# Reworked tensor-engine schedule of the expert-block loop, with output accumulators sharing the gate banks, hoisted waits, preloaded slot registers and re-spaced weight conversions

A Trainium2 kernel in raw Bass for eight cores, reviewed for correctness before it was run.

## The reference

~~~python
import numpy as np
import jax
import jax.numpy as jnp
def _softmax(x, axis=-1):
    return jax.nn.softmax(x, axis=axis)
def _gelu(x):
    return jax.nn.gelu(x, approximate=True)
def _silu(x):
    return jax.nn.silu(x)
def _sigmoid(x):
    return jax.nn.sigmoid(x)
def _layernorm(x, axis=-1, eps=1e-5):
    m = jnp.mean(x, axis=axis, keepdims=True)
    v = jnp.var(x, axis=axis, keepdims=True)
    return (x - m) / jnp.sqrt(v + eps)
def _scatter_add(tgt, idx, src, axis=0):
    return tgt.at[idx].add(src)
def _segment_sum(src, seg, n):
    return jax.ops.segment_sum(src, seg, n)
kernel_name = 'mk_seq_preln_d1_jaxref_2048_ef5930'
def setup_inputs(seed: int = 0):
    np.random.seed(seed)
    _w = jnp.asarray
    def _L0_attn_setup():
        import jax, jax.numpy as jnp
        import numpy as np
        B, L, D = (4, 4096, 2048)
        EPS = 1e-05
        W_SCALE = 0.02
        def _hgrn_forward(x, Wi, Wf, Wg, g_norm_weight, Wo):
            i = jnp.einsum('bld,ed->ble', x, Wi)
            f = jnp.einsum('bld,ed->ble', x, Wf)
            gate = jax.nn.sigmoid(f)
            i_in = jax.nn.silu(i) * (1.0 - gate)
            def combine(c1, c2):
                a1, b1 = c1
                a2, b2 = c2
                return (a1 * a2, a2 * b1 + b2)
            _, o = jax.lax.associative_scan(combine, (gate, i_in), axis=1)
            g = jnp.einsum('bld,ed->ble', x, Wg)
            rms = jax.lax.rsqrt(jnp.mean(jnp.square(g), axis=-1, keepdims=True) + EPS)
            out = g * rms * g_norm_weight * (o * jax.nn.sigmoid(o))
            return jnp.einsum('ble,de->bld', out, Wo)
        key = jax.random.key(seed)
        kx, ki, kf, kg, ko = jax.random.split(key, 5)
        return {'hidden_states': jax.random.normal(kx, (B, L, D), dtype=jnp.float32), 'Wi': jax.random.normal(ki, (D, D), dtype=jnp.float32) * W_SCALE, 'Wf': jax.random.normal(kf, (D, D), dtype=jnp.float32) * W_SCALE, 'Wg': jax.random.normal(kg, (D, D), dtype=jnp.float32) * W_SCALE, 'g_norm_weight': jnp.ones((D,), dtype=jnp.float32), 'Wo': jax.random.normal(ko, (D, D), dtype=jnp.float32) * W_SCALE}
    _L0_attn_in = _L0_attn_setup()
    def _L0_ffn_setup():
        import jax, jax.numpy as jnp
        import numpy as np
        N_EXPERTS = 8
        TOP_K = 2
        D_MODEL = 2048
        D_FF = 1024
        BATCH, SEQ = (2, 2048)
        def _trunc_normal(key, shape, fan_in):
            std = jnp.sqrt(1.0 / 3.0) / jnp.sqrt(float(fan_in))
            return jax.random.truncated_normal(key, -2.0, 2.0, shape, dtype=jnp.float32) * std
        key = jax.random.key(seed)
        kx, kr, k1, k2, k3 = jax.random.split(key, 5)
        x = jax.random.normal(kx, (BATCH, SEQ, D_MODEL), dtype=jnp.float32)
        router_w = jax.random.uniform(kr, (N_EXPERTS, D_MODEL), dtype=jnp.float32, minval=-1.0, maxval=1.0) / jnp.sqrt(float(D_MODEL))
        w1 = _trunc_normal(k1, (N_EXPERTS, D_MODEL, D_FF), D_MODEL)
        w2 = _trunc_normal(k2, (N_EXPERTS, D_MODEL, D_FF), D_MODEL)
        w3 = _trunc_normal(k3, (N_EXPERTS, D_FF, D_MODEL), D_FF)
        return {'x': x, 'router_w': router_w, 'w1': w1, 'w2': w2, 'w3': w3}
    _L0_ffn_in = _L0_ffn_setup()
    _d = {
        "L0_attn_hidden_states": _L0_attn_in["hidden_states"],
        "L0_attn_Wi": _L0_attn_in["Wi"],
        "L0_attn_Wf": _L0_attn_in["Wf"],
        "L0_attn_Wg": _L0_attn_in["Wg"],
        "L0_attn_g_norm_weight": _L0_attn_in["g_norm_weight"],
        "L0_attn_Wo": _L0_attn_in["Wo"],
        "L0_ffn_router_w": _L0_ffn_in["router_w"],
        "L0_ffn_w1": _L0_ffn_in["w1"],
        "L0_ffn_w2": _L0_ffn_in["w2"],
        "L0_ffn_w3": _L0_ffn_in["w3"],
    }
    _x0 = _d["L0_attn_hidden_states"]
    _d["L0_attn_hidden_states"] = jax.random.normal(jax.random.fold_in(jax.random.key(seed), 1), (8, 2048, 2048), dtype=_x0.dtype)
    del _x0
    return _d
def reference(L0_attn_hidden_states, L0_attn_Wi, L0_attn_Wf, L0_attn_Wg, L0_attn_g_norm_weight, L0_attn_Wo, L0_ffn_router_w, L0_ffn_w1, L0_ffn_w2, L0_ffn_w3):
    def _L0_attn_ref(hidden_states, Wi, Wf, Wg, g_norm_weight, Wo):
        import jax, jax.numpy as jnp
        import numpy as np
        B, L, D = (4, 4096, 2048)
        EPS = 1e-05
        W_SCALE = 0.02
        def _hgrn_forward(x, Wi, Wf, Wg, g_norm_weight, Wo):
            i = jnp.einsum('bld,ed->ble', x, Wi)
            f = jnp.einsum('bld,ed->ble', x, Wf)
            gate = jax.nn.sigmoid(f)
            i_in = jax.nn.silu(i) * (1.0 - gate)
            def combine(c1, c2):
                a1, b1 = c1
                a2, b2 = c2
                return (a1 * a2, a2 * b1 + b2)
            _, o = jax.lax.associative_scan(combine, (gate, i_in), axis=1)
            g = jnp.einsum('bld,ed->ble', x, Wg)
            rms = jax.lax.rsqrt(jnp.mean(jnp.square(g), axis=-1, keepdims=True) + EPS)
            out = g * rms * g_norm_weight * (o * jax.nn.sigmoid(o))
            return jnp.einsum('ble,de->bld', out, Wo)
        return _hgrn_forward(hidden_states, Wi, Wf, Wg, g_norm_weight, Wo)
    def _L0_ffn_ref(x, router_w, w1, w2, w3):
        import jax, jax.numpy as jnp
        import numpy as np
        N_EXPERTS = 8
        TOP_K = 2
        D_MODEL = 2048
        D_FF = 1024
        BATCH, SEQ = (2, 2048)
        def _trunc_normal(key, shape, fan_in):
            std = jnp.sqrt(1.0 / 3.0) / jnp.sqrt(float(fan_in))
            return jax.random.truncated_normal(key, -2.0, 2.0, shape, dtype=jnp.float32) * std
        B, S, D = x.shape
        xf = x.reshape(-1, D)
        n_tokens = xf.shape[0]
        logits = xf @ router_w.T
        topk_vals, topk_idx = jax.lax.top_k(logits, TOP_K)
        topk_weights = jax.nn.softmax(topk_vals, axis=-1)
        gate = jax.nn.silu(jnp.einsum('nd,edf->enf', xf, w1))
        value = jnp.einsum('nd,edf->enf', xf, w2)
        expert_out = jnp.einsum('enf,efd->end', gate * value, w3)
        tok = jnp.arange(n_tokens)[:, None]
        selected = expert_out[topk_idx, tok]
        out = jnp.sum(selected * topk_weights[..., None], axis=1)
        return out.reshape(B, S, D)
    x = L0_attn_hidden_states
    x = x + _L0_attn_ref(_layernorm(x, axis=-1), L0_attn_Wi, L0_attn_Wf, L0_attn_Wg, L0_attn_g_norm_weight, L0_attn_Wo)
    x = x + _L0_ffn_ref(_layernorm(x, axis=-1), L0_ffn_router_w, L0_ffn_w1, L0_ffn_w2, L0_ffn_w3)
    return x
~~~

## The kernel before

This version passed the check below.

Parts that the change does not touch are left out, as marked.

~~~python
import numpy as np
import ml_dtypes
import itertools
from contextlib import ExitStack
import concourse.bass as bass
import concourse.mybir as mybir
from concourse.bass_utils import run_bass_kernel_spmd
F32 = mybir.dt.float32
BF16 = mybir.dt.bfloat16
AF = mybir.ActivationFunctionType
ALU = mybir.AluOpType
AX = mybir.AxisListType
I32 = mybir.dt.int32
U32 = mybir.dt.uint32
U8 = mybir.dt.uint8
RV = bass.RuntimeValue
L = 2048
DM = 2048
EM = 2048
FF = 1024
NEXP = 8
TL = 16
TD = 16
TEm = 16
EPS = 1e-5
NB = 39
PLACE = [4, 2, 0, 1, 3]
PAIR = 32768
UNIT = 128 * 8192
SKIP = UNIT
_CACHED = {}
CONVERTED = [6 * e + i for e in range(1, NEXP) for i in (4, 5)]
UNITS = ([(m, c) for c in range(4) for m in range(4)]
         + [(m, c) for m in range(4, 12) for c in range(4)]
         + [(m, c) for c in range(4) for m in range(12, 16)])
LAST_USE = {m: max(n for n, u in enumerate(UNITS) if u[0] == m) for m in range(16)}
NU = len(UNITS)
# ... lines 38 to 44 left out
CF_EYE, CF_SRC, CF_PL, CF_MK, CF_R = 194, 202, 205, 210, 218
CF_N = 219
# ... lines 47 to 51 left out
def _const_f():
# ... lines 53 to 62 left out
    for e in range(NEXP):
        if e < 7:
            c[e, CF_SRC] = 6 * (e + 1) + 1 if e > 0 else 0
            c[e, CF_SRC + 1] = 6 * (e + 1) + 3
            c[e, CF_SRC + 2] = 6 * (e + 1) + 5
# ... lines 68 to 71 left out
def free_operands(eng, i, which):
    for o in list(i.ins.ins) + list(i.ins.outs):
        if isinstance(o, mybir.RegisterAccessPattern) and o.reg_ap_offset:
            eng.free_register(bass.RegisterHandle(o.reg_ap_offset, which))
def build():
    nc = bass.Bass("TRN2", target_bir_lowering=False)
    xin = nc.dram_tensor("x", [L, DM], F32, kind="ExternalInput").ap()
    wfig_d = nc.dram_tensor("wfig", [3 * TEm, 128, DM], F32, kind="ExternalInput").ap()
    wo_d = nc.dram_tensor("wo4", [4, 128, 4 * DM], F32, kind="ExternalInput").ap()
    gw_d = nc.dram_tensor("gwv", [128, TEm], F32, kind="ExternalInput").ap()
    rw_d = nc.dram_tensor("rw", [128, TD * NEXP], F32, kind="ExternalInput").ap()
    wffn_d = nc.dram_tensor("wffn", [6 * NEXP, 128, 8192], F32, kind="ExternalInput").ap()
    yout = nc.dram_tensor("y", [L + 128, DM], F32, kind="ExternalOutput").ap()
    ident_dram = nc.inline_tensor(np.eye(128, dtype=ml_dtypes.bfloat16), name="identc")
    wbf = nc.dram_tensor("wbf", [6 * NEXP, 128, 8192], BF16).ap()
    xn2d = nc.dram_tensor("xn2d", [L, DM], BF16).ap()
    cbf_dram = nc.inline_tensor(_const_bf(), name="cbfc")
    cf_dram = nc.inline_tensor(_const_f(), name="cfc")
    with ExitStack() as ctx:
        sem = lambda name: ctx.enter_context(nc.semaphore(name))
# ... lines 92 to 149 left out
        s_idx = sem("slot_indices")
        s_tab = sem("block_tables")
        s_w0 = [sem(f"first_weights{i}") for i in range(4)]
        s_lr = [[sem(f"w{u + 1}_ahead{i}") for i in range(3)] for u in range(2)]
        s_lu = [[sem(f"w{u + 1}_urgent{i}") for i in range(2)] for u in range(2)]
        s_l3 = [sem(f"w3_next{i}") for i in range(2)]
        s_xg = [sem("gathered0"), sem("gathered1")]
        s_sc = [sem("scattered0"), sem("scattered1")]
        s_tx = sem("xg_transposed")
        s_te = sem("xgT_ready")
        s_gm = sem("gate_mm")
        s_vm = sem("value_mm")
        s_sg = sem("gate_silu")
        s_h = sem("h_ready")
        s_th = sem("h_transposed")
        s_the = sem("hT_ready")
        s_ym = sem("y_mm")
        s_ya = sem("y_evicted_act")
        s_yv = sem("y_evicted_dve")
        sb = lambda n_, s_, d_: ctx.enter_context(nc.sbuf_tensor(n_, s_, d_))
        ident = sb("identsb", [128, 128], BF16)
# ... lines 171 to 194 left out
        idxs = misc[:, 160:320].bitcast(U32)
        wslot = misc[:, 320:480].bitcast(F32)
        tblk = misc[0:1, 480:480 + 160 * TB_N].bitcast(I32)
        tpk = misc[0:1, 1760:1840].bitcast(I32)
        with ExitStack() as st:
            sa = lambda n_, s_, d_: st.enter_context(nc.sbuf_tensor(n_, s_, d_))
# ... lines 201 to 209 left out
        with ExitStack() as st:
            sa = lambda n_, s_, d_: st.enter_context(nc.sbuf_tensor(n_, s_, d_))
# ... lines 212 to 217 left out
        with ExitStack() as st:
            sa = lambda n_, s_, d_: st.enter_context(nc.sbuf_tensor(n_, s_, d_))
# ... lines 220 to 227 left out
        with ExitStack() as st:
            sa = lambda n_, s_, d_: st.enter_context(nc.sbuf_tensor(n_, s_, d_))
# ... lines 230 to 232 left out
            hb = sa("hb", [128, FF], BF16)
            hT = sa("hT", [128, FF], BF16)
            yb = [sa(f"y{i}", [128, DM], F32) for i in range(2)]
            sgb = sa("sgb", [128, 1024], F32)
        with ExitStack() as st:
            sa = lambda n_, s_, d_: st.enter_context(nc.sbuf_tensor(n_, s_, d_))
# ... lines 239 to 243 left out
        with ExitStack() as st:
            ps = lambda n_, s_, d_: st.enter_context(nc.psum_tensor(n_, s_, d_))
# ... lines 246 to 249 left out
        with ExitStack() as st:
            ps = lambda n_, s_, d_: st.enter_context(nc.psum_tensor(n_, s_, d_))
# ... lines 252 to 255 left out
        with ExitStack() as st:
            ps = lambda n_, s_, d_: st.enter_context(nc.psum_tensor(n_, s_, d_))
            pgt = [ps(f"pgt{i}", [128, 512], F32) for i in range(2)]
            pvl = [ps(f"pvl{i}", [128, 512], F32) for i in range(2)]
            pyq = [ps(f"pyq{i}", [128, 512], F32) for i in range(2)]
            pth = ps("pth", [128, 1024], BF16)
            ptx = ps("ptx", [128, 1024], BF16)
        xnT4 = xnT[:].rearrange("p (c k l) -> p c k l", c=4, k=16)
        wtile = lambda j: (wta if j % 12 < 8 else wtb)[:, (j % 12) % 8 * 2048:(j % 12) % 8 * 2048 + 2048]
        u_at = lambda m, c: u[:, c * 8192 + m * 512:c * 8192 + m * 512 + 512]
        block = ctx.enter_context(nc.Block())
# ... lines 267 to 294 left out
        def _(q):
# ... lines 296 to 301 left out
                if i > TL:
                    q.wait_ge(s_st2, i - TL)
                q.tensor_tensor(out=pw[:, 0:1], in0=mv[:, 2 * i + 1:2 * i + 2], in1=hf[:, 1:2],
                                op=ALU.add).then_inc(s_pw, np_.one())
                q.tensor_tensor(out=pw[:, 1:2], in0=mv[:, 2 * i:2 * i + 1], in1=hf[:, 2:3],
                                op=ALU.mult).then_inc(s_pw, np_.one())
                q.wait_ge(s_pw, np_.n)
                q.tensor_tensor(out=lnsc[:, i:i + 1], in0=pw[:, 0:1], in1=hf[:, 0:1],
                                op=ALU.pow).then_inc(s_pw, np_.one())
                q.wait_ge(s_pw, np_.n)
                q.tensor_tensor(out=lnb[:, i:i + 1], in0=pw[:, 1:2], in1=lnsc[:, i:i + 1],
                                op=ALU.mult).then_inc(done, 1)
            later = iter(CONVERTED)
            def convert(count):
                for _ in range(count):
                    n = next(later)
                    q.dma_start(out=wbf[n], in_=wffn_d[n]).then_inc(s_pre, 16)
            q.wait_ge(s_x[1], 16)
            q.wait_ge(s_hf, 3)
            for j in range(3 * TEm):
                if j == 3:
                    for t in range(4):
                        rstd(t, s_st)
                if j == 6:
                    rstd(4, s_st)
                if j == 12:
                    for t in range(5, TL):
                        rstd(t, s_st)
                        if t >= 7 and t % 2 == 1:
                            convert(1)
                if j >= 12:
                    m, w = divmod(j - 12, 3)
                    q.wait_ge((s_f, s_i, s_g)[w], LAST_USE[m] + 1)
                q.dma_start(out=wtile(j), in_=wfig_d[j]).then_inc(s_w[j % 12], 16)
                if j % 3 == 2 and j // 3 >= 8:
                    convert(2 if j // 3 == 8 else 1)
                if j == 11:
                    q.dma_start(out=rwT[:], in_=rw_d).then_inc(s_rw, 16)
            for c in range(4):
                q.wait_ge(s_g, 52 + 4 * c)
                q.dma_start(out=wot[:, c * 8192:(c + 1) * 8192], in_=wo_d[c]).then_inc(s_wo[c], 16)
            def unit_load(n, s):
                slot = 2 * PLACE[n // 2] + n % 2
                q.dma_start(out=ring[:, slot * 16384:(slot + 1) * 16384].bitcast(BF16),
                            in_=wffn_d[n]).then_inc(s, 16)
            unit_load(0, s_w0[0])
            unit_load(1, s_w0[0])
            for t in range(8):
                rstd(TL + t, s_st2)
            q.wait_ge(s_om, 32)
            unit_load(2, s_w0[1])
            unit_load(3, s_w0[1])
            for t in range(8, TL):
                rstd(TL + t, s_st2)
            q.wait_ge(s_om, 64)
            unit_load(4, s_w0[2])
            unit_load(5, s_w0[2])
            def gather(b):
                q.indirect_dma_start(out=xg[b % 2][:], out_offset=None, in_=xn2d,
                                     in_offset=bass.IndirectOffsetOnAxis(ap=idxg[:, b:b + 1], axis=0)
                                     ).then_inc(s_xg[b % 2], 16)
            def scatter(b):
                q.wait_ge(s_ya, 2 * b + 2)
                q.wait_ge(s_yv, 2 * b + 2)
                if b >= 1:
                    q.wait_ge(s_sc[(b - 1) % 2], 16 * ((b - 1) // 2 + 1))
                q.indirect_dma_start(out=yout, out_offset=bass.IndirectOffsetOnAxis(ap=idxs[:, b:b + 1], axis=0),
                                     in_=yb[b % 2][:], in_offset=None,
                                     compute_op=ALU.add).then_inc(s_sc[b % 2], 16)
            flat = [w.rearrange("u p c -> (u p c)") for w in (wffn_d, wbf)]
            def pair_load(b, col, dcol, s):
                rs = q.alloc_register(f"src_{b}_{col}")
                rd = q.alloc_register(f"dst_{b}_{col}")
                q.reg_load(rs, tblk[0:1, b * TB_N + TB_SRC + col:b * TB_N + TB_SRC + col + 1])
                q.reg_load(rd, tblk[0:1, b * TB_N + dcol:b * TB_N + dcol + 1])
                vs = RV.of_register_unchecked(rs, min_val=0, max_val=46 * UNIT)
                vd = RV.of_register_unchecked(rd, min_val=0, max_val=4 * PAIR,
# ... lines 379 to 392 left out
            gather(1)
            unit_load(6, s_w0[3])
            unit_load(7, s_w0[3])
            q.wait_ge(s_tab, 3)
            q.wait_ge(s_yd, 16)
            q.wait_ge(s_pre, 16 * len(CONVERTED))
            for b in range(NB):
                if b >= 1:
                    q.wait_ge(s_ym, 4 * b)
                if b + 2 < NB:
                    q.wait_ge(s_tx, 2 * b + 2)
                    gather(b + 2)
                if b >= 1:
                    scatter(b - 1)
                if b < NB - 1:
                    pair_load(b, 2, TB_D1, s_lu[0][b % 2])
                    pair_load(b, 3, TB_D2, s_lu[1][b % 2])
                    if b < NB - 2:
                        pair_load(b, 0, TB_D1, s_lr[0][b % 3])
                        pair_load(b, 1, TB_D2, s_lr[1][b % 3])
                    q.wait_ge(s_gm, 2 * b + 2)
                    pair_load(b, 4, TB_S, s_l3[b % 2])
            scatter(NB - 1)
            q.wait_ge(s_sc[0], 16 * ((NB + 1) // 2))
            q.wait_ge(s_sc[1], 16 * (NB // 2))
        @block.tensor
        def _(pe):
# ... lines 420 to 459 left out
            def sums(t0, t1):
# ... lines 461 to 463 left out
                i.then_inc(s_ssq, 1)
            def oproj(t, q4, es):
                for e in es:
                    i = pe.matmul(out=po[q4][:], lhsT=u_at(e, t // 4)[:, t % 4 * 128:(t % 4 + 1) * 128],
                                  rhs=wot[:, e * 2048 + q4 * 512:e * 2048 + (q4 + 1) * 512],
                                  start=(e == 0), stop=(e == 15))
                return i
# ... lines 471 to 480 left out
            def logits(t):
                pe.wait_ge(s_te2, 2 * t + 2)
                if t >= 1:
                    pe.wait_ge(s_lc, t)
                    pe.wait_ge(s_pr, t)
                else:
                    pe.wait_ge(s_u, NU)
                for k in range(TD):
# ... lines 489 to 496 left out
            def tabmm(t):
                pe.wait_ge(s_jv, 10 * t + 10)
                for c in range(2):
                    i = pe.matmul(out=pss[:], lhsT=er[:, c * 128:(c + 1) * 128], rhs=jv[:, c * 512:(c + 1) * 512],
                                  start=(t == 0 and c == 0), stop=(t == TL - 1 and c == 1))
                i.then_inc(s_td, 1)
            pe.wait_ge(s_cs, 32)
# ... lines 504 to 510 left out
            for c in range(3):
                pe.wait_ge(s_wo[c], 16)
            for q4 in range(4):
                oproj(0, q4, range(12))
            pe.wait_ge(s_wo[3], 16)
            for q4 in range(4):
                oproj(0, q4, range(12, 16)).then_inc(s_om, 1)
            pe.wait_ge(s_acc, NU)
            pe.wait_ge(s_rms, 1)
            sums(12, 16)
            pe.wait_ge(s_u, NU)
            for t in range(1, TL):
                for q4 in range(4):
                    pe.wait_ge(s_x2, 4 * (t - 1) + q4 + 1)
                    oproj(t, q4, range(16)).then_inc(s_om, 1)
                    if q4 == 0 and t >= 2:
                        posmm(t - 2)
                    if q4 == 1:
                        tr2(t - 1)
                        if t >= 3:
                            tabmm(t - 3)
                logits(t - 1)
            tabmm(TL - 3)
            posmm(TL - 2)
            tr2(TL - 1)
            logits(TL - 1)
            tabmm(TL - 2)
            posmm(TL - 1)
            tabmm(TL - 1)
            pe.wait_ge(s_pm, 2)
            for f in range(4):
                i = pe.matmul(out=plog[:, 144 + f * 40:184 + f * 40], lhsT=tabs[:, f * 128:(f + 1) * 128], rhs=perm[:],
                              start=True, stop=True)
            i.then_inc(s_fd, 1)
            pe.wait_ge(s_tt, 6)
            pe.matmul(out=pss[:, 0:400], lhsT=cbf[:, 128:256], rhs=tcol[:], start=True, stop=True).then_inc(s_tm, 1)
            def tr_x(b, h):
                if h == 0:
                    pe.wait_ge(s_xg[b % 2], 16 * (b // 2 + 1))
                if 2 * b + h >= 1:
                    pe.wait_ge(s_te, 2 * b + h)
                for k in range(8):
                    i = pe.transpose(out=ptx[:, k * 128:(k + 1) * 128],
                                     in_=xg[b % 2][:, h * 1024 + k * 128:h * 1024 + (k + 1) * 128],
                                     identity=ident[:])
                i.then_inc(s_tx, 1)
            def tr_h(b, h):
                pe.wait_ge(s_h, 2 * b + h + 1)
                for k in range(4):
                    f = h * 4 + k
                    i = pe.transpose(out=pth[:, f * 128:(f + 1) * 128], in_=hb[:, f * 128:(f + 1) * 128],
                                     identity=ident[:])
                i.then_inc(s_th, 1)
            rws = [[pe.alloc_register(f"slot_w{i}_{p}") for i in range(3)] for p in range(2)]
            rpk = pe.alloc_register("slots_packed")
            cnt = itertools.count()
            def mm(dst, lhs, r, off, start, stop):
                x = pe.alloc_register(f"addr{next(cnt)}")
                pe.reg_alu(x, r, off, ALU.add)
                vx = RV.of_register_unchecked(x, min_val=0, max_val=5 * PAIR - 1024,
                                              guaranteed_mod_val=0, out_of_modulus=1024)
                i = pe.matmul(out=dst, lhsT=lhs, rhs=ring[:, bass.ds(vx, 1024)].bitcast(BF16),
                              start=start, stop=stop)
                free_operands(pe, i, x.engine)
                pe.free_register(x)
                return i
            def up(b, pt, r, fh, ks):
                for k in ks:
                    i = mm(pt[fh][:], xgT[b % 2][:, k * 128:(k + 1) * 128], r, k * 2048 + fh * 1024,
                           k == 0, k == 15)
                return i
            def down(rw, q4, ks):
                for k in ks:
                    i = mm(pyq[q4 % 2][:], hT[:, k * 128:(k + 1) * 128], rw[2], k * 4096 + q4 * 1024,
                           k == 0, k == 7)
                return i
            def places(b):
                if b % 2 == 0:
                    pe.reg_load(rpk, tpk[0:1, b // 2:b // 2 + 1])
                for i in range(3):
                    at = 15 - 9 * (b % 2) - 3 * i
                    if at > 0:
                        pe.reg_alu(rws[b % 2][i], rpk, at, ALU.logical_shift_left)
                    else:
                        pe.reg_alu(rws[b % 2][i], rpk, -at, ALU.logical_shift_right)
                    pe.reg_alu(rws[b % 2][i], rws[b % 2][i], 7 << 15, ALU.bitwise_and)
            def gate_waits(b):
                if b == 0:
                    pe.wait_ge(s_w0[0], 32)
                    pe.wait_ge(s_w0[1], 32)
                else:
                    pe.wait_ge(s_lu[0][(b - 1) % 2], 16 * ((b - 1) // 2 + 1))
                    pe.wait_ge(s_sg, 2 * b)
                if b == 1:
                    pe.wait_ge(s_w0[3], 32)
                if b >= 2:
                    pe.wait_ge(s_lr[0][(b - 2) % 3], 16 * ((b - 2) // 3 + 1))
                pe.wait_ge(s_te, 2 * b + 2)
            tr_x(0, 0)
            tr_x(0, 1)
            pe.wait_ge(s_tab, 3)
            places(0)
            gate_waits(0)
            for b in range(NB):
                rw = rws[b % 2]
                for fh in range(2):
                    up(b, pgt, rw[0], fh, range(16)).then_inc(s_gm, 1)
                if b >= 1:
                    pe.wait_ge(s_lu[1][(b - 1) % 2], 16 * ((b - 1) // 2 + 1))
                    if b >= 2:
                        pe.wait_ge(s_lr[1][(b - 2) % 3], 16 * ((b - 2) // 3 + 1))
                    pe.wait_ge(s_h, 2 * b)
                up(b, pvl, rw[1], 0, range(16)).then_inc(s_vm, 1)
                up(b, pvl, rw[1], 1, range(8))
                if b >= 1:
                    pe.wait_ge(s_the, 2 * b)
                tr_h(b, 0)
                up(b, pvl, rw[1], 1, range(8, 16)).then_inc(s_vm, 1)
                if b + 1 < NB:
                    tr_x(b + 1, 0)
                if b >= 1:
                    pe.wait_ge(s_l3[(b - 1) % 2], 16 * ((b - 1) // 2 + 1))
                    pe.wait_ge(s_ya, 2 * b)
                    pe.wait_ge(s_yv, 2 * b)
                else:
                    pe.wait_ge(s_w0[2], 32)
                pe.wait_ge(s_the, 2 * b + 1)
                down(rw, 0, range(4))
                tr_h(b, 1)
                down(rw, 1, range(4))
                pe.wait_ge(s_the, 2 * b + 2)
                down(rw, 0, range(4, 8)).then_inc(s_ym, 1)
                down(rw, 1, range(4, 8)).then_inc(s_ym, 1)
                if b + 1 < NB:
                    tr_x(b + 1, 1)
                    places(b + 1)
                pe.wait_ge(s_ya, 2 * b + 1)
                down(rw, 2, range(8)).then_inc(s_ym, 1)
                if b + 1 < NB:
                    gate_waits(b + 1)
                pe.wait_ge(s_yv, 2 * b + 1)
                down(rw, 3, range(8)).then_inc(s_ym, 1)
        @block.vector
        def _(v):
            k = Tally()
            def rsqrt(dst, n):
                x, y, z, a = (nw[:, 16 * i:16 * i + n] for i in range(4))
                v.wait_ge(s_dv, k.n)
                v.tensor_single_scalar(out=a.bitcast(I32), in_=x.bitcast(I32), scalar=1,
                                       op=ALU.arith_shift_right).then_inc(s_dv, k.one())
                v.wait_ge(s_dv, k.n)
                v.tensor_scalar(y.bitcast(I32), a.bitcast(I32), -1, 0x5f3759df, ALU.mult, ALU.add).then_inc(s_dv, k.one())
                for i, c in enumerate((1.0, 0.25, 0.0625)):
                    v.wait_ge(s_dv, k.n)
                    v.tensor_tensor(out=a, in0=x, in1=y, op=ALU.mult).then_inc(s_dv, k.one())
                    v.wait_ge(s_dv, k.n)
                    v.scalar_tensor_tensor(out=a, in0=a, scalar=c, in1=y, op0=ALU.mult,
                                           op1=ALU.mult).then_inc(s_dv, k.one())
                    v.wait_ge(s_dv, k.n)
                    v.scalar_tensor_tensor(out=z, in0=a, scalar=-3.0, in1=y, op0=ALU.add,
                                           op1=ALU.mult).then_inc(s_dv, k.one())
                    y, z = z, y
                v.wait_ge(s_dv, k.n)
                v.tensor_scalar_mul(dst, y, -0.125).then_inc(s_dv, k.one())
                v.wait_ge(s_dv, k.n)
            def stats(src, i):
                for j in range(4):
                    v.bn_stats(out=bnst[:, j * 6:(j + 1) * 6],
                               in_=src[:, j * 512:(j + 1) * 512]).then_inc(s_dv, k.one())
                finish_stats(i)
# ... lines 681 to 701 left out
            for n, (m, c) in enumerate(UNITS):
# ... lines 703 to 714 left out
                v.tensor_tensor_scan(out=ob[p][:], data0=gate[p][:], data1=xs[p][:],
                                     initial=carry[:, m:m + 1] if c > 0 else 0.0,
                                     op0=ALU.mult, op1=ALU.subtract).then_inc(s_scan, 1)
                v.wait_ge(s_scan, n + 1)
# ... lines 719 to 730 left out
                if m == 0:
                    v.tensor_copy(out=a_c, in_=gq[p][:]).then_inc(s_acc, 1)
                else:
                    v.wait_ge(s_acc, n)
                    v.tensor_tensor(out=a_c, in0=a_c, in1=gq[p][:], op=ALU.add).then_inc(s_acc, 1)
# ... lines 736 to 763 left out
            def place(t):
# ... lines 765 to 779 left out
                v.wait_ge(s_dv, k.n)
                v.tensor_single_scalar(out=ji, in_=sli, scalar=127, op=ALU.bitwise_and).then_inc(s_dv, k.one())
                v.tensor_single_scalar(out=ri, in_=sli, scalar=7, op=ALU.arith_shift_right).then_inc(s_dv, k.one())
                v.tensor_tensor(out=wlo, in0=w2, in1=whb[:], op=ALU.subtract).then_inc(s_dv, k.one())
# ... lines 784 to 802 left out
            for t in range(TL):
# ... lines 804 to 807 left out
                v.wait_ge(s_xr[t % 3], 16 * (t // 3 + 1))
                for q4 in range(4):
                    cs = slice(q4 * 512, (q4 + 1) * 512)
                    v.wait_ge(s_om, 4 * t + q4 + 1)
                    v.scalar_tensor_tensor(out=xr[t % 3][:, cs], in0=po[q4][:], scalar=rms[:, t:t + 1],
                                           in1=xr[t % 3][:, cs], op0=ALU.mult, op1=ALU.add).then_inc(s_x2, 1)
                    v.wait_ge(s_x2, 4 * t + q4 + 1)
                    if t >= 1 and q4 == 0:
                        v.wait_ge(s_mv, TL + t)
                    v.bn_stats(out=bnst[:, q4 * 6:(q4 + 1) * 6], in_=xr[t % 3][:, cs]).then_inc(s_dv, k.one())
                    if q4 == 1 and t >= 2:
                        place(t - 2)
                finish_stats(TL + t)
# ... lines 821 to 855 left out
            v.scalar_tensor_tensor(out=tf, in0=fld(1), scalar=128.0, in1=tf, op0=ALU.mult, op1=ALU.add).then_inc(s_rt, 1)
            v.tensor_copy(out=wslot, in_=fld(2)).then_inc(s_rt, 1)
            v.wait_ge(s_rt, 11)
            v.tensor_scalar(idxg, tf, -1.0, 0.0, ALU.add, ALU.max).then_inc(s_idx, 1)
            v.scalar_tensor_tensor(out=idxs, in0=tf, scalar=-1.0, in1=pad, op0=ALU.add, op1=ALU.add).then_inc(s_idx, 1)
            v.wait_ge(s_rt, 12)
            v.tensor_tensor(out=wslot, in0=wslot, in1=fld(3), op=ALU.add).then_inc(s_idx, 1)
            e16, e2, nb1, gt1 = rsm[:, 240:256], rsm[:, 256:258], rsm[:, 258:259], rsm[:, 259:260]
            cg, cu = rsm[:, 260:262], rsm[:, 262:264]
# ... lines 865 to 898 left out
            v.tensor_copy(out=pk, in_=pss[0:1, 200:400]).then_inc(s_rt, 1)
            v.tensor_scalar(tb3[:, TB_SRC:TB_N, :], five(0, 5), float(UNIT), -float(SKIP), ALU.mult,
                            ALU.add).then_inc(s_tab, 1)
            v.tensor_single_scalar(out=tb3[:, 0:3, :], in_=five(5, 8), scalar=float(PAIR), op=ALU.mult).then_inc(s_tab, 1)
            v.wait_ge(s_rt, 24)
            v.scalar_tensor_tensor(out=pk[:, 0:40], in0=pk[:, 120:160], scalar=8.0, in1=pk[:, 0:40],
                                   op0=ALU.mult, op1=ALU.add).then_inc(s_rt, 1)
            v.wait_ge(s_rt, 25)
            v.scalar_tensor_tensor(out=pk[:, 0:40], in0=pk[:, 160:200], scalar=64.0, in1=pk[:, 0:40],
                                   op0=ALU.mult, op1=ALU.add).then_inc(s_rt, 1)
            v.wait_ge(s_rt, 26)
            pk2 = pk[:, 0:40].rearrange("p (g i) -> p i g", i=2)
            v.scalar_tensor_tensor(out=tpk, in0=pk2[:, 1, :], scalar=512.0, in1=pk2[:, 0, :],
                                   op0=ALU.mult, op1=ALU.add).then_inc(s_tab, 1)
            v.wait_ge(s_idx, 3)
            for b in range(NB):
                for h in range(2):
                    hh = slice(h * 512, h * 512 + 512)
                    v.wait_ge(s_vm, 2 * b + h + 1)
                    v.wait_ge(s_sg, 2 * b + h + 1)
                    if b >= 1:
                        v.wait_ge(s_th, 2 * (b - 1) + h + 1)
                    v.tensor_tensor(out=hb[:, hh], in0=sgb[:, hh], in1=pvl[h][:], op=ALU.mult).then_inc(s_h, 1)
                    v.wait_ge(s_th, 2 * b + h + 1)
                    if b >= 1:
                        v.wait_ge(s_ym, 4 * b)
                    v.tensor_copy(out=hT[:, hh], in_=pth[:, hh]).then_inc(s_the, 1)
                for j in range(2):
                    q4 = 2 * j + 1
                    v.wait_ge(s_ym, 4 * b + q4 + 1)
                    if b >= 2:
                        v.wait_ge(s_sc[b % 2], 16 * (b // 2))
                    v.tensor_scalar_mul(yb[b % 2][:, q4 * 512:(q4 + 1) * 512], pyq[1][:],
                                        wslot[:, b:b + 1]).then_inc(s_yv, 1)
        @block.scalar
        def _(a):
            def apply1(t):
                a.wait_ge(s_st, t + 1)
                if t >= 2:
                    a.wait_ge(s_tx1, 2 * (t - 2) + 2)
                a.activation(out=xn[t % 2][:], in_=xb[t % 4][:], func=AF.Identity, bias=lnb[:, t:t + 1],
                             scale=lnsc[:, t:t + 1]).then_inc(s_ap, 1)
            def evict0(t):
                a.wait_ge(s_tx1, 2 * t + 1)
                a.activation(out=xnT4[:, t // 4, 0:8, t % 4 * 128:(t % 4 + 1) * 128],
                             in_=pt1[0][:].rearrange("p (k l) -> p k l", k=8), func=AF.Copy).then_inc(s_te0, 1)
            apply1(0)
            apply1(1)
            for t in range(4):
                evict0(t)
                if t + 2 <= 4:
                    apply1(t + 2)
            for n in range(NU):
                p = n % 2
                a.wait_ge(s_f, n + 1)
                if n >= 2:
                    a.wait_ge(s_scan, n - 1)
                a.activation(out=gate[p][:], in_=pf[p][:], func=AF.Sigmoid).then_inc(s_sf, 1)
                a.wait_ge(s_i, n + 1)
                if n >= 2:
                    a.wait_ge(s_u, n - 1)
                a.activation(out=xs[p][:], in_=pi[p][:], func=AF.Sigmoid).then_inc(s_si, 1)
                if n + 4 < TL:
                    evict0(n + 4)
                a.wait_ge(s_g, n + 1)
                if n >= 2:
                    a.wait_ge(s_acc, n - 1)
                a.activation(out=gq[p][:], in_=pg[p][:], func=AF.Square).then_inc(s_sq, 1)
                a.wait_ge(s_scan, n + 1)
                a.activation(out=xs[p][:], in_=ob[p][:], func=AF.Sigmoid).then_inc(s_so, 1)
                if n + 5 < TL:
                    apply1(n + 5)
            def evict2(t):
                for h in range(2):
                    a.wait_ge(s_tx2, 2 * t + h + 1)
                    if t >= 2 and h == 0:
                        a.wait_ge(s_lg, t - 1)
                    a.activation(out=xn2T[t % 2][:, h * 1024:(h + 1) * 1024], in_=pt2[h][:],
                                 func=AF.Copy).then_inc(s_te2, 1)
            a.wait_ge(s_ssq, 2)
            def share(t):
                a.wait_ge(s_da, t + 1)
                a.activation(out=wab[:, 16 + t:17 + t], in_=wab[:, t:t + 1], func=AF.Sigmoid).then_inc(s_wa, 1)
            for t in range(TL):
                if t >= 2:
                    share(t - 2)
                if t >= 1:
                    evict2(t - 1)
                a.wait_ge(s_st2, t + 1)
                if t >= 2:
                    a.wait_ge(s_xd[t % 2], 16 * (t // 2))
                a.activation(out=xn2[t % 2][:], in_=xr[t % 3][:], func=AF.Identity, bias=lnb[:, 16 + t:17 + t],
                             scale=lnsc[:, 16 + t:17 + t]).then_inc(s_ap2, 1)
            share(TL - 2)
            evict2(TL - 1)
            share(TL - 1)
            a.wait_ge(s_idx, 3)
            def evict_x(b, h):
                a.wait_ge(s_tx, 2 * b + h + 1)
                a.activation(out=xgT[b % 2][:, h * 1024:(h + 1) * 1024], in_=ptx[:], func=AF.Copy).then_inc(s_te, 1)
            evict_x(0, 0)
            evict_x(0, 1)
            for b in range(NB):
                for fh in range(2):
                    a.wait_ge(s_gm, 2 * b + fh + 1)
                    if b >= 1:
                        a.wait_ge(s_h, 2 * (b - 1) + fh + 1)
                    a.activation(out=sgb[:, fh * 512:(fh + 1) * 512], in_=pgt[fh][:], func=AF.Silu).then_inc(s_sg, 1)
                if b + 1 < NB:
                    evict_x(b + 1, 0)
                for j in range(2):
                    q4 = 2 * j
                    if j == 1 and b + 1 < NB:
                        evict_x(b + 1, 1)
                    a.wait_ge(s_ym, 4 * b + q4 + 1)
                    if b >= 2:
                        a.wait_ge(s_sc[b % 2], 16 * (b // 2))
                    a.activation(out=yb[b % 2][:, q4 * 512:(q4 + 1) * 512], in_=pyq[0][:], func=AF.Copy,
                                 scale=wslot[:, b:b + 1]).then_inc(s_ya, 1)
    return nc
def _ffn_tiles(w1, w2, w3):
    up = lambda w: w.reshape(NEXP, 2, 8, 128, FF).transpose(0, 1, 3, 2, 4).reshape(NEXP, 2, 128, 8192)
    dn = lambda w: w.reshape(NEXP, 2, 4, 128, DM).transpose(0, 1, 3, 2, 4).reshape(NEXP, 2, 128, 8192)
    t = np.concatenate([up(w1), up(w2), dn(w3)], axis=1)
    return np.ascontiguousarray(t.reshape(6 * NEXP, 128, 8192))
def _fig_tiles(ws):
    t = [w.reshape(TEm, 128, TD, 128).transpose(0, 3, 2, 1) for w in ws]
    return np.ascontiguousarray(np.stack(t, axis=1).reshape(3 * TEm, 128, DM))
def kernel(L0_attn_hidden_states, L0_attn_Wi, L0_attn_Wf, L0_attn_Wg,
           L0_attn_g_norm_weight, L0_attn_Wo, L0_ffn_router_w,
           L0_ffn_w1, L0_ffn_w2, L0_ffn_w3):
    x = np.ascontiguousarray(np.asarray(L0_attn_hidden_states, dtype=np.float32))
    ws = {
        "wfig": _fig_tiles([np.asarray(w, dtype=np.float32) for w in (L0_attn_Wf, L0_attn_Wi, L0_attn_Wg)]),
        "wo4": np.ascontiguousarray(np.asarray(L0_attn_Wo, dtype=np.float32).T.reshape(4, 4, 128, DM)
                                    .transpose(0, 2, 1, 3).reshape(4, 128, 4 * DM)),
        "gwv": np.ascontiguousarray(np.asarray(L0_attn_g_norm_weight, dtype=np.float32).reshape(TEm, 128).T),
        "rw": np.ascontiguousarray(np.asarray(L0_ffn_router_w, dtype=np.float32).reshape(NEXP, TD, 128)
                                   .transpose(2, 1, 0).reshape(128, TD * NEXP)),
        "wffn": _ffn_tiles(np.asarray(L0_ffn_w1, dtype=np.float32), np.asarray(L0_ffn_w2, dtype=np.float32),
                           np.asarray(L0_ffn_w3, dtype=np.float32)),
    }
    if "nc" not in _CACHED:
        _CACHED["nc"] = build()
    nc = _CACHED["nc"]
    in_maps = [dict(ws, x=x[i]) for i in range(8)]
    res = run_bass_kernel_spmd(nc, in_maps, core_ids=list(range(8)))
# ... lines 1046 to 1048 left out
~~~

## The change

The change aims to keep the tensor engine from stalling in the 39-block expert loop. The four quarters of the down projection each get their own PSUM bank by reusing the two gate banks once the SiLU has read them. Semaphore waits move ahead of their use and sit between short runs of matmuls, and the packed slot table is read into 20 registers once instead of every second block. The 14 weight conversions are spread more evenly over the projection loads.

~~~diff
--- before.py
+++ after.py
@@ -326,16 +326,14 @@
                     rstd(4, s_st)
                 if j == 12:
                     for t in range(5, TL):
                         rstd(t, s_st)
-                        if t >= 7 and t % 2 == 1:
-                            convert(1)
                 if j >= 12:
                     m, w = divmod(j - 12, 3)
                     q.wait_ge((s_f, s_i, s_g)[w], LAST_USE[m] + 1)
                 q.dma_start(out=wtile(j), in_=wfig_d[j]).then_inc(s_w[j % 12], 16)
-                if j % 3 == 2 and j // 3 >= 8:
-                    convert(2 if j // 3 == 8 else 1)
+                if j % 3 == 2 and j // 3 >= 4:
+                    convert(2 if j // 3 in (8, 9) else 1)
                 if j == 11:
                     q.dma_start(out=rwT[:], in_=rw_d).then_inc(s_rw, 16)
             for c in range(4):
                 q.wait_ge(s_g, 52 + 4 * c)
@@ -544,12 +542,8 @@
             i.then_inc(s_fd, 1)
             pe.wait_ge(s_tt, 6)
             pe.matmul(out=pss[:, 0:400], lhsT=cbf[:, 128:256], rhs=tcol[:], start=True, stop=True).then_inc(s_tm, 1)
             def tr_x(b, h):
-                if h == 0:
-                    pe.wait_ge(s_xg[b % 2], 16 * (b // 2 + 1))
-                if 2 * b + h >= 1:
-                    pe.wait_ge(s_te, 2 * b + h)
                 for k in range(8):
                     i = pe.transpose(out=ptx[:, k * 128:(k + 1) * 128],
                                      in_=xg[b % 2][:, h * 1024 + k * 128:h * 1024 + (k + 1) * 128],
                                      identity=ident[:])
@@ -561,9 +555,9 @@
                     i = pe.transpose(out=pth[:, f * 128:(f + 1) * 128], in_=hb[:, f * 128:(f + 1) * 128],
                                      identity=ident[:])
                 i.then_inc(s_th, 1)
             rws = [[pe.alloc_register(f"slot_w{i}_{p}") for i in range(3)] for p in range(2)]
-            rpk = pe.alloc_register("slots_packed")
+            rpk = [pe.alloc_register(f"slots_packed{i}") for i in range(20)]
             cnt = itertools.count()
             def mm(dst, lhs, r, off, start, stop):
                 x = pe.alloc_register(f"addr{next(cnt)}")
                 pe.reg_alu(x, r, off, ALU.add)
@@ -580,77 +574,106 @@
                            k == 0, k == 15)
                 return i
             def down(rw, q4, ks):
                 for k in ks:
-                    i = mm(pyq[q4 % 2][:], hT[:, k * 128:(k + 1) * 128], rw[2], k * 4096 + q4 * 1024,
+                    i = mm((pyq + pgt)[q4][:], hT[:, k * 128:(k + 1) * 128], rw[2], k * 4096 + q4 * 1024,
                            k == 0, k == 7)
                 return i
-            def places(b):
-                if b % 2 == 0:
-                    pe.reg_load(rpk, tpk[0:1, b // 2:b // 2 + 1])
-                for i in range(3):
-                    at = 15 - 9 * (b % 2) - 3 * i
-                    if at > 0:
-                        pe.reg_alu(rws[b % 2][i], rpk, at, ALU.logical_shift_left)
-                    else:
-                        pe.reg_alu(rws[b % 2][i], rpk, -at, ALU.logical_shift_right)
-                    pe.reg_alu(rws[b % 2][i], rws[b % 2][i], 7 << 15, ALU.bitwise_and)
-            def gate_waits(b):
-                if b == 0:
-                    pe.wait_ge(s_w0[0], 32)
-                    pe.wait_ge(s_w0[1], 32)
+            def places(b, i):
+                at = 15 - 9 * (b % 2) - 3 * i
+                if at > 0:
+                    pe.reg_alu(rws[b % 2][i], rpk[b // 2], at, ALU.logical_shift_left)
                 else:
-                    pe.wait_ge(s_lu[0][(b - 1) % 2], 16 * ((b - 1) // 2 + 1))
-                    pe.wait_ge(s_sg, 2 * b)
-                if b == 1:
-                    pe.wait_ge(s_w0[3], 32)
-                if b >= 2:
-                    pe.wait_ge(s_lr[0][(b - 2) % 3], 16 * ((b - 2) // 3 + 1))
-                pe.wait_ge(s_te, 2 * b + 2)
+                    pe.reg_alu(rws[b % 2][i], rpk[b // 2], -at, ALU.logical_shift_right)
+                pe.reg_alu(rws[b % 2][i], rws[b % 2][i], 7 << 15, ALU.bitwise_and)
+            pe.wait_ge(s_tab, 3)
+            for i in range(20):
+                pe.reg_load(rpk[i], tpk[0:1, i:i + 1])
+            for i in range(3):
+                places(0, i)
+            pe.wait_ge(s_xg[0], 16)
             tr_x(0, 0)
+            pe.wait_ge(s_te, 1)
             tr_x(0, 1)
-            pe.wait_ge(s_tab, 3)
-            places(0)
-            gate_waits(0)
+            pe.wait_ge(s_w0[0], 32)
+            pe.wait_ge(s_w0[1], 32)
+            pe.wait_ge(s_te, 2)
             for b in range(NB):
                 rw = rws[b % 2]
-                for fh in range(2):
-                    up(b, pgt, rw[0], fh, range(16)).then_inc(s_gm, 1)
+                up(b, pgt, rw[0], 0, range(16)).then_inc(s_gm, 1)
+                if b >= 1:
+                    pe.wait_ge(s_yv, 2 * b - 1)
+                up(b, pgt, rw[0], 1, range(8))
                 if b >= 1:
                     pe.wait_ge(s_lu[1][(b - 1) % 2], 16 * ((b - 1) // 2 + 1))
-                    if b >= 2:
-                        pe.wait_ge(s_lr[1][(b - 2) % 3], 16 * ((b - 2) // 3 + 1))
+                up(b, pgt, rw[0], 1, range(8, 11))
+                if b >= 2:
+                    pe.wait_ge(s_lr[1][(b - 2) % 3], 16 * ((b - 2) // 3 + 1))
+                up(b, pgt, rw[0], 1, range(11, 14))
+                if b >= 1:
                     pe.wait_ge(s_h, 2 * b)
-                up(b, pvl, rw[1], 0, range(16)).then_inc(s_vm, 1)
-                up(b, pvl, rw[1], 1, range(8))
+                up(b, pgt, rw[0], 1, range(14, 16)).then_inc(s_gm, 1)
+                up(b, pvl, rw[1], 0, range(8))
+                if b + 1 < NB:
+                    pe.wait_ge(s_xg[(b + 1) % 2], 16 * ((b + 1) // 2 + 1))
+                up(b, pvl, rw[1], 0, range(8, 12))
                 if b >= 1:
                     pe.wait_ge(s_the, 2 * b)
+                up(b, pvl, rw[1], 0, range(12, 16)).then_inc(s_vm, 1)
+                up(b, pvl, rw[1], 1, range(2))
+                pe.wait_ge(s_sg, 2 * b + 1)
+                up(b, pvl, rw[1], 1, range(2, 5))
+                if b >= 1:
+                    pe.wait_ge(s_ya, 2 * b)
+                up(b, pvl, rw[1], 1, range(5, 8))
                 tr_h(b, 0)
-                up(b, pvl, rw[1], 1, range(8, 16)).then_inc(s_vm, 1)
+                up(b, pvl, rw[1], 1, range(8, 10))
+                if b >= 1:
+                    pe.wait_ge(s_yv, 2 * b)
+                up(b, pvl, rw[1], 1, range(10, 12))
+                pe.wait_ge(s_sg, 2 * b + 2)
+                up(b, pvl, rw[1], 1, range(12, 14))
+                if b >= 1:
+                    pe.wait_ge(s_l3[(b - 1) % 2], 16 * ((b - 1) // 2 + 1))
+                else:
+                    pe.wait_ge(s_w0[2], 32)
+                up(b, pvl, rw[1], 1, range(14, 16)).then_inc(s_vm, 1)
                 if b + 1 < NB:
                     tr_x(b + 1, 0)
-                if b >= 1:
-                    pe.wait_ge(s_l3[(b - 1) % 2], 16 * ((b - 1) // 2 + 1))
-                    pe.wait_ge(s_ya, 2 * b)
-                    pe.wait_ge(s_yv, 2 * b)
-                else:
-                    pe.wait_ge(s_w0[2], 32)
                 pe.wait_ge(s_the, 2 * b + 1)
+                down(rw, 2, range(4))
+                tr_h(b, 1)
+                down(rw, 3, range(4))
                 down(rw, 0, range(4))
-                tr_h(b, 1)
-                down(rw, 1, range(4))
+                if b + 1 < NB:
+                    pe.wait_ge(s_te, 2 * b + 3)
+                    tr_x(b + 1, 1)
+                down(rw, 1, range(2))
+                if b + 1 < NB:
+                    places(b + 1, 0)
+                down(rw, 1, range(2, 4))
                 pe.wait_ge(s_the, 2 * b + 2)
-                down(rw, 0, range(4, 8)).then_inc(s_ym, 1)
-                down(rw, 1, range(4, 8)).then_inc(s_ym, 1)
+                down(rw, 2, range(4, 8)).then_inc(s_ym, 1)
                 if b + 1 < NB:
-                    tr_x(b + 1, 1)
-                    places(b + 1)
-                pe.wait_ge(s_ya, 2 * b + 1)
-                down(rw, 2, range(8)).then_inc(s_ym, 1)
+                    places(b + 1, 1)
+                down(rw, 3, range(4, 8)).then_inc(s_ym, 1)
                 if b + 1 < NB:
-                    gate_waits(b + 1)
-                pe.wait_ge(s_yv, 2 * b + 1)
-                down(rw, 3, range(8)).then_inc(s_ym, 1)
+                    places(b + 1, 2)
+                down(rw, 0, range(4, 6))
+                if b + 1 < NB:
+                    pe.wait_ge(s_lu[0][b % 2], 16 * (b // 2 + 1))
+                down(rw, 0, range(6, 8)).then_inc(s_ym, 1)
+                if b == 0:
+                    pe.wait_ge(s_w0[3], 32)
+                if 1 <= b < NB - 1:
+                    pe.wait_ge(s_lr[0][(b - 1) % 3], 16 * ((b - 1) // 3 + 1))
+                down(rw, 1, range(4, 6))
+                if b + 1 < NB:
+                    pe.wait_ge(s_te, 2 * b + 4)
+                down(rw, 1, range(6, 7))
+                if b + 1 < NB:
+                    pe.wait_ge(s_ya, 2 * b + 1)
+                down(rw, 1, range(7, 8)).then_inc(s_ym, 1)
         @block.vector
         def _(v):
             k = Tally()
             def rsqrt(dst, n):
@@ -923,13 +946,13 @@
                     if b >= 1:
                         v.wait_ge(s_ym, 4 * b)
                     v.tensor_copy(out=hT[:, hh], in_=pth[:, hh]).then_inc(s_the, 1)
                 for j in range(2):
-                    q4 = 2 * j + 1
-                    v.wait_ge(s_ym, 4 * b + q4 + 1)
+                    q4 = 3 - 2 * j
+                    v.wait_ge(s_ym, 4 * b + 2 * j + 2)
                     if b >= 2:
                         v.wait_ge(s_sc[b % 2], 16 * (b // 2))
-                    v.tensor_scalar_mul(yb[b % 2][:, q4 * 512:(q4 + 1) * 512], pyq[1][:],
+                    v.tensor_scalar_mul(yb[b % 2][:, q4 * 512:(q4 + 1) * 512], (pgt if j == 0 else pyq)[1][:],
                                         wslot[:, b:b + 1]).then_inc(s_yv, 1)
         @block.scalar
         def _(a):
             def apply1(t):
@@ -1005,17 +1028,16 @@
                         a.wait_ge(s_h, 2 * (b - 1) + fh + 1)
                     a.activation(out=sgb[:, fh * 512:(fh + 1) * 512], in_=pgt[fh][:], func=AF.Silu).then_inc(s_sg, 1)
                 if b + 1 < NB:
                     evict_x(b + 1, 0)
+                    evict_x(b + 1, 1)
                 for j in range(2):
-                    q4 = 2 * j
-                    if j == 1 and b + 1 < NB:
-                        evict_x(b + 1, 1)
-                    a.wait_ge(s_ym, 4 * b + q4 + 1)
+                    q4 = 2 - 2 * j
+                    a.wait_ge(s_ym, 4 * b + 2 * j + 1)
                     if b >= 2:
                         a.wait_ge(s_sc[b % 2], 16 * (b // 2))
-                    a.activation(out=yb[b % 2][:, q4 * 512:(q4 + 1) * 512], in_=pyq[0][:], func=AF.Copy,
-                                 scale=wslot[:, b:b + 1]).then_inc(s_ya, 1)
+                    a.activation(out=yb[b % 2][:, q4 * 512:(q4 + 1) * 512], in_=(pgt if j == 0 else pyq)[0][:],
+                                 func=AF.Copy, scale=wslot[:, b:b + 1]).then_inc(s_ya, 1)
     return nc
 def _ffn_tiles(w1, w2, w3):
     up = lambda w: w.reshape(NEXP, 2, 8, 128, FF).transpose(0, 1, 3, 2, 4).reshape(NEXP, 2, 128, 8192)
     dn = lambda w: w.reshape(NEXP, 2, 4, 128, DM).transpose(0, 1, 3, 2, 4).reshape(NEXP, 2, 128, 8192)
~~~

## The check

The check is the build for the chip, then a run in the instruction-level simulator with its race detector on. The run must end, and the outputs must be finite and agree with the reference within bounds. The ways it can end:

A. it passes
B. a data race: two accesses to the same memory (SBUF, PSUM or DRAM) that nothing orders, a PSUM bank conflict among them
C. a semaphore race: a wait that different increments can meet, or an increment or clear that is not ordered with a wait and can change what the wait sees
D. deadlock or hang: instructions wait on each other for ever, whether the build finds the cycle, the simulator stops, or the run times out
E. NaN or inf turns up in an output or on the way
F. wrong values: finite, but they differ from the reference by more than the check allows
G. a read of memory that was never written or still holds another tile's data, or an access out of bounds
H. the build refuses the kernel: no space, an operand or instruction that the hardware rules do not allow, or a check of the builder such as low-precision accumulation
I. the chip stops the program with an error

## The review, before the run

**Gate banks, now with two uses (highest risk).**
- `pgt[0]` is written by the gate matmuls, read by SiLU, written by `down(rw, 2, ...)`, and read by ScalarE.
- SiLU before down is covered by `pe.wait_ge(s_sg, 2 * b + 1)` for bank 0 and `2 * b + 2` for bank 1. Both come before the first `down`.
- Eviction before the next gate: block b ends with `pe.wait_ge(s_ya, 2 * b + 1)`, and ScalarE's first eviction is now q4=2, which reads `pgt[0]`.
- For `pgt[1]`, block b+1 waits `s_yv >= 2(b+1)-1 = 2b+1`. That is VectorE's first eviction, q4=3.

**Output order.**
- `s_ym` rises in the order q4 = 2, 3, 0, 1.
- ScalarE waits 4b+1 (q4=2) and 4b+3 (q4=0). VectorE waits 4b+2 (q4=3) and 4b+4 (q4=1). Each wait matches its source bank and its `yb` columns.
- `pyq` reuse is held by `s_ya >= 2b` and `s_yv >= 2b`, both inside the second value half.

**ptx, xg, xgT.**
- The waits left `tr_x`. `tr_x(b+1,0)` needs `s_te >= 2b+2`, which the previous block's `pe.wait_ge(s_te, 2 * b + 4)` gives (`s_te, 2` before block 0).
- `tr_x(b+1,1)` has `s_te >= 2b+3` directly in front.
- The `s_xg` wait for block b+1 precedes both transposes. Gather b+2 still follows `s_tx >= 2b+2`.

**pth, hb, hT, pvl.**
- The two halves of `pth` share a bank. `tr_h(b,1)` follows `s_the >= 2b+1`, and `tr_h(b,0)` follows `s_the >= 2b`, so no write meets VectorE's read.
- All k<4 runs of `down` come after `s_the >= 2b+1`. All k>=4 runs come after `2b+2`.
- `pvl` is rewritten only after `s_h >= 2b`.

**Weights.**
- w1 for block b+1 waits on `s_lu[0][b%2]` and `s_lr[0][(b-1)%3]`, or on `s_w0[3]` at b=0. The values equal the old `gate_waits(b+1)`.
- w2 waits precede the first value matmul, and w3 waits precede the first `down`.
- Each reused load semaphore is reissued only after an `s_ym` or `s_gm` value that follows the previous wait. No wait can be met by a later load.
- The last blocks wait for load indices up to 37 (urgent, w3) and 36 (ahead), all of which are issued.

**Deadlock.**
- ScalarE now runs both `evict_x` calls before its evictions. `tr_x(b+1,1)` needs only the first eviction of `ptx`, and it precedes every `s_ym` increment of the block.
- The `s_ya >= 2b+1` wait before the last matmul needs `s_ym` 4b+1, already given, and scatter b-2, issued in GpSimd's trip b-1.
- The urgent load awaited late in block b is issued after `s_ym >= 4b` and scatter b-1. Neither depends on block b.
- Waiting on `s_tab` before the first transposes needs only earlier VectorE work.

**Accumulation.**
- The split ranges cover 0..15 and 0..7 once each, with `start` at k=0 and `stop` at the end.
- Four groups are open together, in four different banks. The Trainium skill page "PSUM — Partial Sum Buffer" says a starting matmul clears bits only in its own bank, so none disturbs another.

**Registers.**
- `tpk` holds 80 bytes, so 20 words. `b // 2` reaches 19.
- `places(b+1, i)` writes the parity that block b does not read. The shifts are unchanged.
- 27 named PE registers plus temporaries are live in this part. The pool size is not shown, so this is a small build risk.

**Conversions.** j//3 = 4..15 gives 12, plus one extra each at 8 and 9, so 14 = `len(CONVERTED)`. The iterator does not run dry, and `s_pre` still reaches its target.

**Least trusted place.** Block 0's q4=3 write into `yb[0]` used to follow `gate_waits(1)`, and through it GpSimd's `s_yd` wait. It no longer does. The q4 = 0, 1 and 2 quarters never had that ordering and passed, so an overlap confined to the last quarter is unlikely. The overlaid allocations are not shown, so some doubt remains.

Chances: A 86%, B 4%, C 1%, D 3%, E 1%, F 1%, G 1%, H 3%, I 0%.

Forecast: A.

## The result

The version passed the check. It also gave the right result on a Trainium2 chip.

## Which parts matter

Each of these was run through the same check:

- the change without its part at lines 548 to 551 (from `if h == 0:`) of the kernel before: passed the check

## Why

**Gate banks used twice a block.** `(pyq + pgt)[q4]` puts quarters 2 and 3 into `pgt[0]` and `pgt[1]`.

Each bank passes from SiLU to `down`. `down(rw, 2, range(4))` follows `tr_h(b, 0)`, whose `s_h >= 2b+1` wait is met only by a VectorE multiply that itself waited for `s_sg >= 2b+1`. `down(rw, 3, range(4))` follows `tr_h(b, 1)`, which reaches `s_sg >= 2b+2` the same way. The explicit `s_sg` waits state that order a second time.

Each bank then passes from eviction to the next gate. For `pgt[0]`, `pe.wait_ge(s_ya, 2 * b + 1)` stands before the last matmul of block b, and ScalarE's first eviction of the block is number 2b+1. For `pgt[1]`, `pe.wait_ge(s_yv, 2 * b - 1)` in block b names VectorE's first eviction of block b-1. Lowering either value by one would let gate matmuls overwrite a bank still being read (not run).

**Eviction numbering.** `s_ym` now rises in the order 2, 3, 0, 1. `q4 = 2 - 2 * j` with `4 * b + 2 * j + 1`, and `q4 = 3 - 2 * j` with `4 * b + 2 * j + 2`, follow it. Had ScalarE kept its old order, quarter 0 from `pyq[0]` first, it would have read that bank at 4b+1, before its sum was complete, and `s_ya = 2b+1` would no longer have stood for `pgt[0]` (not run).

**Transposes without inner waits.** `tr_x(b+1,0)` needs `s_te >= 2b+2`. The previous block's `pe.wait_ge(s_te, 2 * b + 4)` gives it, and `pe.wait_ge(s_te, 2)` gives it for b=0. `tr_x(b+1,1)` has `s_te >= 2b+3` in front. The gather is awaited inside the first value half.

One run bears on this: with the old waits kept inside `tr_x` and the rest changed, the check also passed. So the removal is not needed for correctness, and it does no harm. With the old waits back, the hoisted ones are duplicates, so that run does not test them alone. The full version, which rests on them, passed too.

**Order on ScalarE.** Both `evict_x` calls now precede the evictions. On the tensor engine, `tr_x(b + 1, 1)` stands before every `s_ym` increment of block b and before `pe.wait_ge(s_ya, 2 * b + 1)`. If it stood after that wait, the tensor engine would wait for an eviction that ScalarE reaches only after `evict_x(b + 1, 1)`, which needs the transpose. That would hang (not run).

**Open accumulations.** Four sums are open at once in four separate 2 KiB banks. Each has `start` at k=0 only, and the split ranges cover k once each.

**hT and pth.** Every k<4 run of `down` follows `s_the >= 2b+1`, and every k>=4 run follows `2b+2`. `tr_h(b, 1)` writes `pth` only after VectorE has copied the first half out.

**Counts.** `j // 3` from 4 to 15 gives 12 conversions, and 8 and 9 add one each: 14, the length of `CONVERTED`. One fewer would leave `s_pre` short of 224 and GpSimd waiting for ever; one more would exhaust the iterator at build (not run). `tpk` holds 80 bytes, so 20 words, and `b // 2` ends at 19.

**Not settled.** No run removes a hoisted wait, so which of them are strictly needed is not shown. What shares memory with `yb` stands in lines left out.

## On a chip

The result on a Trainium2 chip was right, so nothing is known to be open for that run. A simulator run follows one timing, with a race detector that looks for accesses nothing orders, while the Trainium skill page "PSUM — Partial Sum Buffer" says that two engines in one bank and quadrant at once end in an error or wrong data. The safety of the shared gate banks at other timings rests on the semaphore order in the code.

## The review in hindsight

The forecast was right. The deciding step was to follow each gate bank through its full cycle and match `s_ya >= 2b+1` and `s_yv >= 2b-1` to the first eviction of each engine under the new quarter order. The second was to check that `tr_x(b+1,1)` precedes every `s_ym` increment of the block, which closes the deadlock that hoisting `evict_x(b + 1, 1)` could have made.

One count needs a gloss. The review counts "27 named PE registers plus temporaries". The code shown allocates 6 for `rws` and 20 for `rpk`, which is 26 that stay live; the count reaches 27 with the `addr` register that `mm` allocates and frees for each matmul. It changes nothing. The doubt over block 0's last quarter of `yb[0]` was fair: that ordering through `s_yd` really was dropped for q4=3. The pass shows that the check found no fault there.

## What to carry to other kernels

When an accumulator bank gets a second use in the same loop trip, follow the whole cycle of writer, reader, second writer and second reader, and match each semaphore value to the eviction it now counts. When the order of increments changes, recompute every waiter's number on every engine. When a wait moves out of a helper, find for each call the earlier line that still gives the same value, the prologue and last trip included. When one engine's instructions are reordered, check that no partner waits on something now queued behind a step that needs an output the partner gives only after that wait.
